# A change to a kernel

A Trainium2 kernel in raw Bass. Each change is traced through the code before it is run; then its result is given, and at the end why.

## The inputs

From the reference program:

~~~python
kernel_name = 'mk_adaln_attn_ffn_d1_seqx_r8_8e0554'
~~~

The reference program's inputs, by name, type and shape:

~~~text
x: float32 [32, 32, 512]
cond_128: float32 [32, 128]
fside_S_0: float32 [32]
L0_cond_W0: float32 [128, 128]
L0_cond_b0: float32 [128]
L0_cond_W1: float32 [128, 128]
L0_cond_b1: float32 [128]
L0_cond_W2: float32 [128, 8]
L0_cond_b2: float32 [8]
L0_cond_weight: float32 [8, 32, 32, 1]
L0_cond_bias_k: float32 [8, 32]
L0_attn_w1: float32 [512, 512]
L0_attn_w2: float32 [512, 512]
L0_attn_b2: float32 [512]
L0_attn_sparse_mask: float32 [512, 512]
L0_cond2_weight: float32 [32, 8, 9]
L0_cond2_c_weight: float32 [32, 128]
L0_ffn_W_org: float32 [512, 512]
L0_ffn_lora_down: float32 [8, 512, 64]
L0_ffn_lora_up: float32 [8, 64, 512]
L0_ffn_lora_keys: float32 [8, 128]
L0_ffn_Wq: float32 [128, 512]
~~~

## The kernel

This version passes the check below. Parts that the changes do not touch are left out, as marked.

~~~python
from contextlib import ExitStack
import concourse.bass as bass
from concourse import mybir
ALU = mybir.AluOpType
ACT = mybir.ActivationFunctionType
AX = mybir.AxisListType
F32 = mybir.dt.float32
F32R = mybir.dt.float32r
P = 128
B, C, L = 32, 32, 512
# ... lines 11 to 20 stand in the diff
BG = TG * BT
# ... lines 22 to 28 stand in the diff
    for name, n in parts:
        out[name] = (at, at + n)
        at += n
# ... lines 32 to 38 stand in the diff
            return ctx.enter_context(nc.sbuf_tensor(name, shape, dt))
        def sem(name):
            return ctx.enter_context(nc.semaphore(name))
        small_sb = sb("small_sb", [P, PACK_N])
        const_sb = sb("const_sb", [P, CONST_N])
        ones = sb("ones", [P, P])
# ... lines 45 to 51 stand in the diff
        w1_hi = sb("w1_hi", [P, Q, L], F32R)
        w1_lo = sb("w1_lo", [P, Q, L], F32R)
        w2_hi = sb("w2_hi", [P, Q, L], F32R)
        w2_lo = sb("w2_lo", [P, Q, L], F32R)
        mask_sb = sb("mask_sb", [P, Q, L])
        s32 = sb("s32", [P, 2, L])
# ... lines 58 to 60 left out
        x1 = sb("x1", [P, NT, L])
        cond32 = sb("cond32", [P, 2, Q, P])
# ... lines 63 to 66 left out
        down_hi = sb("down_hi", [P, Q, L], F32R)
        down_lo = sb("down_lo", [P, Q, L], F32R)
        ffn_hi = sb("ffn_hi", [P, Q, L], F32R)
# ... lines 70 to 80 stand in the diff
        h2 = sb("h2", [P, B])
        logits = sb("logits", [B, KC])
        att_max = sb("att_max", [B, 1])
        att_exp = sb("att_exp", [B, KC])
# ... lines 85 to 88 left out
        att_t = sb("att_t", [KC, B])
        zsum = sb("zsum", [P, Q, BG])
# ... lines 91 to 96 left out
        coef_rows = sb("coef_rows", [P, Q, BG])
        mix_prod = y_gelu[:, :, :].rearrange("p a b -> p (a b)").rearrange("p (t o k) -> p t o k", t=NT, k=KC)
        down_raw, ffn_raw, up_raw = w1_raw, w2_raw, w1_raw
        z32 = mask_sb[:, 0:2, :].rearrange("p a b -> p (a b)").rearrange("p (q n) -> p q n", q=Q)
        h32 = mask_sb[:, 2:4, :].rearrange("p a b -> p (a b)").rearrange("p (q n) -> p q n", q=Q)
# ... lines 102 to 107 stand in the diff
        def cpart(name, rows=P):
            a, b = CONST[name]
            return const_sb[0:rows, a:b]
        bank = [ctx.enter_context(nc.psum_tensor(f"bank{i}", [P, L], F32)) for i in range(8)]
# ... lines 112 to 118 stand in the diff
        att_t_ps, att_rows_ps = mlp_ps[0:KC, 96:96 + B], mlp_ps[:, 128:128 + NT * KC]
# ... lines 120 to 125 stand in the diff
        x_slot_in = [sem(f"x_slot_in{u}") for u in range(2)]
        w1_hi_ok, w1_lo_ok = sem("w1_hi_ok"), sem("w1_lo_ok")
        w2_hi_ok, w2_lo_ok = sem("w2_hi_ok"), sem("w2_lo_ok")
        ones_ok, zeros_ok = sem("ones_ok"), sem("zeros_ok")
        mlp_mm = sem("mlp_mm")
        gelus = sem("gelus")
        soft = sem("soft")
        att_exp_ok, att_mm = sem("att_exp_ok"), sem("att_mm")
        bias_terms, bias_mm, ctx_terms, ctx_mm = sem("bias_terms"), sem("bias_mm"), sem("ctx_terms"), sem("ctx_mm")
        ctx_ok, bias_ok, keys_mm, keys_ok, mix_ok = sem("ctx_ok"), sem("bias_ok"), sem("keys_mm"), sem("keys_ok"), sem("mix_ok")
        mix_step, mix_sums = sem("mix_step"), sem("mix_sums")
        s_mm, s_hi_ok, s_lo_ok = sem("s_mm"), sem("s_hi_ok"), sem("s_lo_ok")
        s_then_y = sem("s_then_y")
        split_hi, down_ok, ffn_ok, up_ok = sem("split_hi"), sem("down_ok"), sem("ffn_ok"), sem("up_ok")
# ... lines 140 to 146 stand in the diff
        base_mm, out_mm, out_ok, out_stored = sem("base_mm"), sem("out_mm"), sem("out_ok"), sem("out_stored")
        block = ctx.enter_context(nc.Block())
        @block.sync
        def _(sp):
            sp.dma_start(small_sb[:, :], small).then_inc(small_in, 16)
            for d in range(Q):
                sp.dma_start(w1_raw[:, d, :], attn_w1[d]).then_inc(w1_in[d], 16)
                sp.dma_start(w2_raw[:, d, :], attn_w2t[d]).then_inc(w2_in[d], 16)
                if d == 1:
                    sp.dma_start(const_sb[:, :], const).then_inc(const_in, 16)
                    sp.dma_start(kernels_sb[:, :, :], kernels_k).then_inc(kernels_in, 16)
            sp.dma_start(mask_sb[:, :, :], mask).then_inc(mask_in, 16)
            for u in range(2):
                sp.dma_start(x_slot[:, u, :], x[u]).then_inc(x_slot_in[u], 16)
# ... lines 161 to 200 stand in the diff
            def split(raw, hi, lo, done, before):
                for d in range(Q):
                    nc.gpsimd.tensor_copy(hi[:, d, :], raw[:, d, :]).then_inc(split_hi, 1)
                    pool.wait_ge(split_hi, before + d + 1)
                    nc.gpsimd.tensor_tensor(lo[:, d, :], raw[:, d, :], hi[:, d, :].bitcast(F32), ALU.subtract).then_inc(done, 1)
# ... lines 206 to 208 left out
            nc.gpsimd.tensor_tensor(mix_prod[:, NH:NT], att_rows[:, NH:NT, :].unsqueeze(2).broadcast_to([P, NH, C, KC]),
                                    kernels_sb[:, :, :].unsqueeze(1).broadcast_to([P, NH, C, KC]),
                                    ALU.mult).then_inc(mix_sums, 1)
            n, left = 1, KC // 2
            while left:
                pool.wait_ge(mix_sums, n)
                sums = mix_prod[:, NH:NT, :, 0:left] if left > 1 else mix_rows[:, NH:NT, :].unsqueeze(3)
                nc.gpsimd.tensor_tensor(sums, mix_prod[:, NH:NT, :, 0:left], mix_prod[:, NH:NT, :, left:2 * left],
# ... lines 217 to 239 stand in the diff
                nc.scalar.activation(table_dummy[:, n:n + 1], ones[0:1, 0:1], func)
            act.wait_ge(ones_ok, 1)
            load_table(ACT.Gelu, 0)
            def w1_part(d):
                act.wait_ge(w1_in[d], 16)
                nc.scalar.copy(w1_hi[:, d, :], w1_raw[:, d, :]).then_inc(w1_hi_ok, 1)
# ... lines 246 to 261 left out
            def hi_of_cond(t, u, slot_used):
                act.wait_ge(cond_biased, t + 1)
                if slot_used:
                    act.wait_ge(y_mm, t - 1)
                nc.scalar.copy(cond_hi_sb[:, u], cond32[:, u]).then_inc(cond_hi, 1)
            def gelu(t, u, used):
                act.wait_ge(s_then_y, t + Q + 1)
                act.wait_ge(mix_then_x1, used)
                nc.scalar.activation(gelu_sb[:, u, :], y32[:, u, :], ACT.Gelu).then_inc(gelus, 1)
            hi_of_s(0)
            hi_of_s(1)
            hi_of_cond(0, 0, False)
            hi_of_cond(1, 1, False)
# ... lines 275 to 286 stand in the diff
            def router_exps(g):
                act.wait_ge(router_step, g * 3 + 2)
                nc.scalar.activation(router_exp[:, :], router_ps[0:BG, 0:E], ACT.Exp, bias=router_bias[:, :],
                                     scale=ROUTER_SCALE, accum_out=router_sum[:, :]).then_inc(router_exp_ok, 1)
            def hi_of_h(g, slot_used):
                if slot_used:
                    act.wait_ge(out_mm, g * TG)
# ... lines 294 to 307 stand in the diff
                dve.wait_ge(w2_in[d], 16)
                nc.vector.tensor_copy(w2_hi[:, d, :], w2_raw[:, d, :]).then_inc(w2_hi_ok, 1)
                dve.wait_ge(w1_hi_ok, d + 1)
# ... lines 311 to 319 stand in the diff
            nc.vector.tensor_tensor(logits[:, :], logits_ps, part("b2", B), ALU.add).then_inc(soft, 1)
            dve.wait_ge(soft, 1)
            nc.vector.tensor_reduce(att_max[:, :], logits[:, :], AX.X, ALU.max).then_inc(soft, 1)
# ... lines 323 to 332 stand in the diff
            dve.wait_ge(soft, 4)
            nc.vector.tensor_scalar(att[:, :], att_exp[:, :], att_inv[:, 0:1], None, ALU.mult).then_inc(soft, 1)
            dve.wait_ge(soft, 5)
            dve.wait_ge(const_in, 16)
            nc.vector.tensor_tensor(att_tiles[:, :, :], att[:, :].unsqueeze(1).broadcast_to([B, NT, KC]),
                                    cpart("batch_tile", B).unsqueeze(2).broadcast_to([B, NT, KC]),
                                    ALU.mult).then_inc(soft, 1)
            w_parts(3)
# ... lines 341 to 349 stand in the diff
            dve.wait_ge(kernels_in, 16)
            nc.vector.tensor_tensor(mix_prod[:, 0:NH], att_rows[:, 0:NH, :].unsqueeze(2).broadcast_to([P, NH, C, KC]),
                                    kernels_sb[:, :, :].unsqueeze(1).broadcast_to([P, NH, C, KC]),
                                    ALU.mult).then_inc(mix_step, 1)
# ... lines 354 to 361 stand in the diff
                if slot_used:
                    dve.wait_ge(cond_hi, t - 1)
                bias = mix_bias[:, bass.ds(t, 1), :].broadcast_to([P, Q, P])
                nc.vector.tensor_tensor(cond32[:, u], cond_ps[u][:, :].rearrange("p (q n) -> p q n", q=Q),
                                        bias, ALU.add).then_inc(cond_biased, 1)
            def lo_of_cond(t, u, slot_used):
                dve.wait_ge(cond_hi, t + 1)
                if slot_used:
                    dve.wait_ge(y_mm, t - 1)
                nc.vector.tensor_tensor(cond_lo_sb[:, u], cond32[:, u], cond_hi_sb[:, u].bitcast(F32),
                                        ALU.subtract).then_inc(cond_lo, 1)
            def bias_y(t, u):
                dve.wait_ge(y_mm, t + 1)
                dve.wait_ge(gelus, t + 1)
                nc.vector.tensor_tensor(y32[:, u, :], y_ps[u][:, :], b2_sb[:, :], ALU.add).then_inc(s_then_y, 1)
            def residual(t, u):
                dve.wait_ge(gelus, t + 3)
                row = x1[:, bass.ds(t, 1), :].rearrange("p t l -> p (t l)")
                nc.vector.tensor_tensor(row, row, gelu_sb[:, u, :], ALU.add).then_inc(mix_then_x1, 1)
# ... lines 381 to 409 left out
            dve.wait_ge(b2_in, 16)
            dve.wait_ge(x1_in, 16)
# ... lines 412 to 437 stand in the diff
                nc.vector.tensor_tensor(z_lo_sb, z32, z_hi_sb.bitcast(F32), ALU.subtract).then_inc(z_lo, 1)
            def router(g):
                dve.wait_ge(router_mm, g + 1)
                nc.vector.tensor_reduce(router_max[:, :], router_ps[0:BG, 0:E], AX.X, ALU.max).then_inc(router_step, 1)
                dve.wait_ge(router_step, g * 3 + 1)
                nc.vector.tensor_scalar(router_bias[:, :], router_max[:, :], -ROUTER_SCALE, None, ALU.mult).then_inc(router_step, 1)
                dve.wait_ge(router_exp_ok, g + 1)
                nc.vector.reciprocal(router_inv[:, :], router_sum[:, :]).then_inc(router_step, 1)
                dve.wait_ge(router_step, g * 3 + 3)
                nc.vector.tensor_scalar(coef[:, :, :], router_exp[:, :].unsqueeze(2).broadcast_to([BG, E, R]), router_inv[:, 0:1], None, ALU.mult).then_inc(coef_ok, 1)
                dve.wait_ge(coef_mm, g + 1)
                nc.vector.tensor_copy(coef_rows[:, :, :], coef_ps.rearrange("p (q b) -> p q b", q=Q)).then_inc(coef_rows_ok, 1)
            def h_parts(g, slot_used):
                dve.wait_ge(coef_rows_ok, g + 1)
                for v in range(2):
# ... lines 453 to 461 stand in the diff
                    if slot_used and v == 0:
                        dve.wait_ge(out_mm, g * TG)
                    nc.vector.tensor_tensor(h_lo_sb[:, 2 * v:2 * v + 2], h32[:, 2 * v:2 * v + 2],
                                            h_hi_sb[:, 2 * v:2 * v + 2].bitcast(F32), ALU.subtract).then_inc(h_lo, 1)
            def result(g):
                for u in range(TG):
# ... lines 468 to 484 stand in the diff
            def three(dst, lhs_hi, lhs_lo, rhs_hi, rhs_lo, first, last):
                pe.matmul(dst, lhs_hi, rhs_hi, start=first, stop=False)
                pe.matmul(dst, lhs_hi, rhs_lo, start=False, stop=False)
                return pe.matmul(dst, lhs_lo, rhs_hi, start=False, stop=last)
# ... lines 489 to 493 left out
                    pe.wait_ge(s, d + 1)
            def cond(t, u, bank_used):
# ... lines 496 to 502 stand in the diff
                mm.then_inc(cond_mm, 1)
            def y(t, u, s_is_new=False):
                pe.wait_ge(cond_hi, t + 1)
                pe.wait_ge(cond_lo, t + 1)
                pe.wait_ge(s_then_y, t + Q - 1)
                for q in range(Q):
                    if s_is_new:
                        pe.wait_ge(s_hi_ok, q + 1)
                        pe.wait_ge(s_lo_ok, q + 1)
# ... lines 512 to 521 stand in the diff
            pe.wait_ge(ones_ok, 1)
            keep_warm(6)
            pe.wait_ge(small_in, 16)
            pe.matmul(h1_ps, part("w0"), part("emb_t"), start=True, stop=True).then_inc(mlp_mm, 1)
            keep_warm(2)
# ... lines 527 to 536 stand in the diff
                    s_part(q, d)
                if d == 0:
# ... lines 539 to 541 left out
                    pe.matmul(att_rows_ps, cpart("batch_rows", B), att_tiles[:, :, :].rearrange("b t k -> b (t k)"),
                              start=True, stop=True).then_inc(att_mm, 1)
            for q in range(Q):
                for d in range(2, Q):
                    if q == 0:
                        s_wait(d)
                    mm = s_part(q, d)
                mm.then_inc(s_mm, 1)
                if q == 0:
                    pe.wait_ge(bias_terms, 1)
                    pe.wait_ge(mix_step, 1)
                    for v in range(2):
                        mm = pe.matmul(bias_ps[v][:, :], ones[0:KC, :],
                                       mix_bias[0:KC, v * NT // 2:(v + 1) * NT // 2, :].rearrange("k t n -> k (t n)"),
                                       start=True, stop=True)
# ... lines 557 to 563 stand in the diff
            pe.wait_ge(bias_ok, 2)
            for q in range(Q):
                mm = pe.matmul(keys_ps[:, q * E:(q + 1) * E], wq_sb[:, q * P:(q + 1) * P], part("keys_t"), start=True, stop=True)
            mm.then_inc(keys_mm, 1)
            y(0, 0, True)
            pe.wait_ge(mix_then_x1, 1)
            with pe.Fori(0, NT // 2 - 1) as p:
                for k, u in ((p * 2 + 1, 1), (p * 2 + 2, 0)):
# ... lines 572 to 585 stand in the diff
                for q in range(Q):
                    mm = pe.matmul(router_ps[0:BG, 0:E], zsum[:, q, :], folded_keys[:, q, :], start=q == 0, stop=q == Q - 1)
                mm.then_inc(router_mm, 1)
            def h(g, bank_used):
                pe.wait_ge(z_hi, g + 1)
                pe.wait_ge(z_lo, g + 1)
                for c in range(Q):
                    if bank_used and c % 2 == 0:
                        pe.wait_ge(h_ok, g * 2 - 1 + c // 2)
                    for q in range(Q):
                        cols = slice(c * P, (c + 1) * P)
                        mm = three(h_ps[c // 2][:, (c % 2) * NTG:(c % 2 + 1) * NTG], down_hi[:, q, cols], down_lo[:, q, cols],
# ... lines 598 to 600 left out
            def coef_on_rows(g):
                pe.wait_ge(coef_ok, g + 1)
                for c in range(Q):
                    mm = pe.matmul(coef_ps[:, c * BG:(c + 1) * BG],
# ... lines 605 to 607 left out
            def base(g, bank_used):
                for u in range(TG):
                    if bank_used:
                        pe.wait_ge(out_ok, g * TG - TG + u + 1)
                    for q in range(Q):
                        rows = slice(u * P, (u + 1) * P)
                        mm = three(out_ps[u][:, :], z_hi_sb[:, q, rows], z_lo_sb[:, q, rows], ffn_hi[:, q, :], ffn_lo[:, q, :],
                                   q == 0, False)
                mm.then_inc(base_mm, 1)
            def delta(g):
                pe.wait_ge(h_hi, g * 2 + 2)
                pe.wait_ge(h_lo, g * 2 + 2)
                for u in range(TG):
                    for c in range(Q):
                        rows = slice(u * P, (u + 1) * P)
# ... lines 623 to 629 stand in the diff
            router_scores(0)
            pe.wait_ge(down_ok, Q)
            h(0, False)
            coef_on_rows(0)
            pe.wait_ge(ffn_ok, Q)
# ... lines 635 to 650 left out
            delta(NG - 1)
def kernel(**inputs):
    import numpy as np
    import concourse.bacc as bacc
# ... lines 655 to 661 stand in the diff
        full = np.zeros((P, v.shape[1]), v.dtype)
        full[:v.shape[0]] = v
        return full
    def repeat(v, rows=P):
        return np.repeat(v[None, :], rows, axis=0)
    f = np.float32
# ... lines 668 to 709 stand in the diff
    }
    arrays = {f"in_{k}": np.ascontiguousarray(v) for k, v in arrays.items()}
    nc = bacc.Bacc("TRN2", target_bir_lowering=False, num_devices=1)
    args = [nc.dram_tensor(k, v.shape, mybir.dt.from_np(v.dtype), kind="ExternalInput").ap() for k, v in arrays.items()]
# ... lines 714 to 718 stand in the diff
~~~

## The check

Each version is built for the chip and then run in the instruction-level simulator with its race detector on. The run must end, and the outputs must be finite and agree with the reference within bounds. A version can fail by a data race, a semaphore race, a deadlock, NaN or inf, wrong values, a read of memory that it has not written, or a refusal by the build. The simulator fills memory that was never written with NaN and refuses most reads of bytes that still belong to an earlier tile.

## Change 1, to the kernel above

~~~diff
--- before.py
+++ after.py
@@ -11,10 +11,13 @@
 NT = B * C // P
 BT = P // C
 Q = L // P
-M = L // Q
 KC, TAPS, GROUPS, PAD = 8, 9, 4, 4
 E, R = 8, 64
 HID = 128
+PG = C // GROUPS
+RP = P // PG
+M = L // RP
+EDGE = TAPS - 1 - PAD
 TG = 2
 NG = NT // TG
 NH = NT // 2
@@ -22,7 +25,7 @@
 NTG = TG * P
 ROUTER_SCALE = 1.0 / (C * float(P) ** 0.5)
 _PACK = [("emb_t", B), ("w0", HID), ("b0", 1), ("w1", HID), ("b1", 1), ("w2", KC), ("b2", KC),
-         ("keys_t", E), ("ctx_w_t", C), ("ctx_bias", C), ("bias_k", C)]
+         ("keys_t", E), ("ctx_w_t", C), ("ctx_bias", GROUPS), ("bias_k", C)]
 _CONST = [("eye", B), ("batch_rows", P), ("batch_tile", NT), ("own_block", BT)]
 def columns(parts):
     at, out = 0, {}
@@ -32,7 +35,7 @@
     return out, at
 PACK, PACK_N = columns(_PACK)
 CONST, CONST_N = columns(_CONST)
-def adaln_attn_ffn(nc, x, small, const, kernels_k, attn_w1, attn_w2t, mask, attn_b2, wq, conv_w,
+def adaln_attn_ffn(nc, x, small, const, kernels_k, attn_w1, attn_w2t, mask, attn_b2, wq, conv_w, edge_w,
                    ffn_w, lora_down, lora_up, out):
     with ExitStack() as ctx:
         def sb(name, shape, dt=F32):
@@ -45,7 +48,9 @@
         table_dummy = sb("table_dummy", [1, 3])
         kernels_sb = sb("kernels_sb", [P, C, KC])
         wq_sb = sb("wq_sb", [P, L])
-        conv_sb = sb("conv_sb", [P, 3, P])
+        conv_raw = sb("conv_raw", [P, 2, L])
+        conv_hi = sb("conv_hi", [P, 2, L], F32R)
+        conv_lo = sb("conv_lo", [P, 2, L], F32R)
         b2_sb = sb("b2_sb", [P, L])
         w1_raw = sb("w1_raw", [P, Q, L])
         w2_raw = sb("w2_raw", [P, Q, L])
@@ -70,11 +75,11 @@
         ffn_lo = sb("ffn_lo", [P, Q, L], F32R)
         up_hi = sb("up_hi", [P, Q, L], F32R)
         up_lo = sb("up_lo", [P, Q, L], F32R)
-        poly = sb("poly", [P, BG, M + 2])
-        mix = sb("mix", [P, NT, BT, C])
+        mix = sb("mix", [P, NT, C, BT])
         mix_rows = sb("mix_rows", [P, NT, C])
         mix_bias = sb("mix_bias", [P, NT, P])
-        ctx_rows = sb("ctx_rows", [P, NT, P])
+        ctx_w_rep = sb("ctx_w_rep", [P, GROUPS, RP, PG])
+        ctx_sb = sb("ctx_sb", [P, GROUPS, B])
         att_rows = sb("att_rows", [P, NT, KC])
         folded_keys = sb("folded_keys", [P, Q, E])
         h1 = sb("h1", [P, B])
@@ -102,6 +107,14 @@
         def operand(t):
             return t[:, 0:2, :].rearrange("p a b -> p (a b)").rearrange("p (q n) -> p q n", q=Q)
         z_hi_sb, z_lo_sb, h_hi_sb, h_lo_sb = map(operand, (w1_hi, w1_lo, w2_hi, w2_lo))
+        main32, z_nat = s32, cond32[:, :, :, :].rearrange("p a q n -> p (a q n)").rearrange("p (g b m) -> p g b m", g=GROUPS, m=M)
+        main_hi, main_lo, edge = w1_hi[:, 2:4, :], w1_lo[:, 2:4, :], w2_hi[:, 2:4, :]
+        ER = EDGE * PG
+        def edge_view(row, first):
+            return edge[row:row + ER].rearrange("p u (c m) -> p (u c) m", m=M)[:, :, first:first + M - 1]
+        def main_view(t, row, first):
+            return t[row:row + ER].rearrange("p u (c m) -> p (u c) m", m=M)[:, :, first:first + M - 1]
+        spilled = nc.dram_tensor("spilled", (NT, RP, P, M), F32, kind="Internal").ap()
         def part(name, rows=P):
             a, b = PACK[name]
             return small_sb[0:rows, a:b]
@@ -112,7 +125,8 @@
         s_ps = bank[0:4]
         y_ps, out_ps = bank[0:2], bank[0:2]
         z_ps = bank[2:4]
-        ctx_ps, cond_ps, h_ps = bank[4:6], bank[4:6], bank[4:6]
+        cond_ps, h_ps = bank[4:6], bank[4:6]
+        ctx_ps = bank[4][:, 0:GROUPS * B]
         bias_ps = bank[6:8]
         mlp_ps = router_ps = bank[6]
         h1_ps, h2_ps, logits_ps = mlp_ps[:, 0:B], mlp_ps[:, B:2 * B], mlp_ps[0:B, 2 * B:2 * B + KC]
@@ -120,6 +134,7 @@
         keys_ps = coef_ps = bank[7][:, 0:Q * E]
         small_in, const_in, kernels_in, wq_in = sem("small_in"), sem("const_in"), sem("kernels_in"), sem("wq_in")
         conv_in, b2_in, mask_in, x1_in = sem("conv_in"), sem("b2_in"), sem("mask_in"), sem("x1_in")
+        conv_w_ok = sem("conv_w_ok")
         w1_in = [sem(f"w1_in{d}") for d in range(Q)]
         w2_in = [sem(f"w2_in{d}") for d in range(Q)]
         down_in, ffn_in, up_in = sem("down_in"), sem("ffn_in"), sem("up_in")
@@ -140,7 +155,8 @@
         cond_mm, cond_biased, cond_hi, cond_lo = sem("cond_mm"), sem("cond_biased"), sem("cond_hi"), sem("cond_lo")
         y_mm = sem("y_mm")
         mix_then_x1 = sem("mix_then_x1")
-        poly_in, conv_mm, z_ok, z_hi, z_lo = sem("poly_in"), sem("conv_mm"), sem("z_ok"), sem("z_hi"), sem("z_lo")
+        spill_ok, main_in, prep_hi, prep_lo = sem("spill_ok"), sem("main_in"), sem("prep_hi"), sem("prep_lo")
+        conv_mm, z_ok, zt_ok, z_hi, z_lo = sem("conv_mm"), sem("z_ok"), sem("zt_ok"), sem("z_hi"), sem("z_lo")
         zsum_ok, router_mm, router_step, router_exp_ok = sem("zsum_ok"), sem("router_mm"), sem("router_step"), sem("router_exp_ok")
         coef_ok, coef_mm, coef_rows_ok = sem("coef_ok"), sem("coef_mm"), sem("coef_rows_ok")
         h_mm, h_ok, h_hi, h_lo = sem("h_mm"), sem("h_ok"), sem("h_hi"), sem("h_lo")
@@ -161,40 +177,52 @@
             sp.dma_start(b2_sb[:, :], attn_b2).then_inc(b2_in, 16)
             sp.dma_start(wq_sb[:, :], wq).then_inc(wq_in, 16)
             sp.dma_start(x1[:, :, :], x.rearrange("t p l -> p t l")).then_inc(x1_in, 16)
-            sp.dma_start(conv_sb[:, :, :], conv_w).then_inc(conv_in, 16)
+            sp.dma_start(conv_raw[:, 0, :], conv_w).then_inc(conv_in, 16)
+            sp.dma_start(conv_raw[:, 1, :], edge_w).then_inc(conv_in, 16)
             def load_slot(t, u):
                 sp.wait_ge(cond_mm, t - 1)
                 sp.dma_start(x_slot[:, u, :], x[bass.ds(t, 1)].rearrange("t p l -> (t p) l")).then_inc(x_slot_in[u], 16)
-            with sp.Fori(1, NT // 2) as q:
-                load_slot(q * 2, 0)
-                load_slot(q * 2 + 1, 1)
-            def regroup(g):
+            def spill(g):
                 sp.wait_ge(mix_then_x1, g * TG + TG + 1)
                 for u in range(TG):
-                    for b in range(BT):
-                        sp.dma_start(poly[:, u * BT + b, 1:M + 1],
-                                     x1[C * b:C * (b + 1), bass.ds(g * TG + u, 1), :].rearrange("i t (r m) -> i (t r) m", r=Q)
-                                     ).then_inc(poly_in, 16)
+                    t = g * TG + u
+                    sp.dma_start(spilled[bass.ds(t, 1)].rearrange("t r p m -> p (t r) m"),
+                                 x1[:, bass.ds(t, 1), :].rearrange("p t (r m) -> p (t r) m", r=RP)).then_inc(spill_ok, 16)
+            def regroup(g):
+                sp.wait_ge(spill_ok, g * TG * 16 + TG * 16)
+                for u in range(TG):
+                    t = g * TG + u
+                    sp.dma_start(main32[:, u, :], spilled[bass.ds(t, 1)].rearrange("t r (i c) m -> (t r i) (c m)", i=PG)
+                                 ).then_inc(main_in, 16)
             def store(t):
                 sp.wait_ge(out_ok, t + 1)
                 sp.dma_start(out[bass.ds(t, 1)].rearrange("t p l -> (t p) l"), x1[:, bass.ds(t, 1), :].rearrange("p t l -> p (t l)")).then_inc(out_stored, 16)
-            sp.wait_ge(zeros_ok, 2)
+            with sp.Fori(1, NT // 2 - 1) as q:
+                load_slot(q * 2, 0)
+                load_slot(q * 2 + 1, 1)
+            spill(0)
+            load_slot(NT - 2, 0)
+            sp.wait_ge(s_hi_ok, Q)
+            sp.wait_ge(s_lo_ok, Q)
             regroup(0)
-            sp.wait_ge(conv_mm, TG)
+            load_slot(NT - 1, 1)
+            spill(1)
+            sp.wait_ge(prep_hi, 3)
+            sp.wait_ge(prep_lo, 3)
             regroup(1)
-            with sp.Fori(1, NG - 1) as g:
-                sp.wait_ge(conv_mm, g * TG + TG)
-                regroup(g + 1)
-                store(g * TG - TG)
-                store(g * TG - TG + 1)
+            with sp.Fori(0, NG - 2) as g:
+                spill(g + 2)
+                sp.wait_ge(prep_hi, g * 3 + 6)
+                sp.wait_ge(prep_lo, g * 3 + 6)
+                regroup(g + 2)
+                store(g * TG)
+                store(g * TG + 1)
             for t in range(NT - 2 * TG, NT):
                 store(t)
             sp.wait_ge(out_stored, 16 * NT)
         @block.gpsimd
         def _(pool):
             nc.gpsimd.memset(ones[:, :], 1.0).then_inc(ones_ok, 1)
-            nc.gpsimd.memset(poly[:, :, 0:1], 0.0).then_inc(zeros_ok, 1)
-            nc.gpsimd.memset(poly[:, :, M + 1:M + 2], 0.0).then_inc(zeros_ok, 1)
             for d in range(Q):
                 pool.wait_ge(w2_hi_ok, d + 1)
                 nc.gpsimd.tensor_tensor(w2_lo[:, d, :], w2_raw[:, d, :], w2_hi[:, d, :].bitcast(F32), ALU.subtract).then_inc(w2_lo_ok, 1)
@@ -217,23 +245,32 @@
                                         ALU.add).then_inc(mix_sums, 1)
                 n, left = n + 1, left // 2
             pool.wait_ge(mix_sums, n)
-            nc.gpsimd.tensor_tensor(mix[:, NH:NT], mix_rows[:, NH:NT, :].unsqueeze(2).broadcast_to([P, NH, BT, C]),
-                                    cpart("own_block").unsqueeze(1).unsqueeze(3).broadcast_to([P, NH, BT, C]),
+            nc.gpsimd.tensor_tensor(mix[:, NH:NT], mix_rows[:, NH:NT, :].unsqueeze(3).broadcast_to([P, NH, C, BT]),
+                                    cpart("own_block").unsqueeze(1).unsqueeze(1).broadcast_to([P, NH, C, BT]),
                                     ALU.mult).then_inc(mix_then_x1, 1)
             pool.wait_ge(w1_hi_ok, Q)
             pool.wait_ge(w1_lo_ok, Q)
             pool.dma_start(down_raw[:, :, :], lora_down).then_inc(down_in, 16)
+            pool.wait_ge(conv_in, 32)
+            nc.gpsimd.tensor_copy(conv_hi[:, 0, :], conv_raw[:, 0, :]).then_inc(split_hi, 1)
+            nc.gpsimd.tensor_copy(conv_hi[:, 1, :], conv_raw[:, 1, :]).then_inc(split_hi, 1)
+            pool.wait_ge(split_hi, 2)
+            nc.gpsimd.tensor_tensor(conv_lo[:, 0, :], conv_raw[:, 0, :], conv_hi[:, 0, :].bitcast(F32), ALU.subtract).then_inc(conv_w_ok, 1)
+            nc.gpsimd.tensor_tensor(conv_lo[0:2 * ER, 1, :], conv_raw[0:2 * ER, 1, :], conv_hi[0:2 * ER, 1, :].bitcast(F32),
+                                    ALU.subtract).then_inc(conv_w_ok, 1)
+            pool.wait_ge(s_mm, Q)
+            nc.gpsimd.memset(edge.bitcast(F32), 0.0).then_inc(zeros_ok, 1)
             pool.wait_ge(down_in, 16)
             pool.wait_ge(w2_hi_ok, Q)
             pool.wait_ge(w2_lo_ok, Q)
             pool.dma_start(ffn_raw[:, :, :], ffn_w).then_inc(ffn_in, 16)
-            split(down_raw, down_hi, down_lo, down_ok, 0)
+            split(down_raw, down_hi, down_lo, down_ok, 2)
             pool.wait_ge(down_ok, Q)
             pool.dma_start(up_raw[:, :, :], lora_up).then_inc(up_in, 16)
             pool.wait_ge(ffn_in, 16)
-            split(ffn_raw, ffn_hi, ffn_lo, ffn_ok, Q)
+            split(ffn_raw, ffn_hi, ffn_lo, ffn_ok, Q + 2)
             pool.wait_ge(up_in, 16)
-            split(up_raw, up_hi, up_lo, up_ok, 2 * Q)
+            split(up_raw, up_hi, up_lo, up_ok, 2 * Q + 2)
         @block.scalar
         def _(act):
             def load_table(func, n):
@@ -275,12 +312,19 @@
             hi_of_s(2)
             hi_of_s(3)
             gelu(0, 0, 1)
-            with act.Fori(0, NT // 2 - 1) as q:
+            with act.Fori(0, NT // 2 - 2) as q:
                 for k, u in ((q * 2 + 1, 1), (q * 2 + 2, 0)):
                     hi_of_cond(k + 1, 1 - u, True)
                     gelu(k, u, k)
+            def prep(g, slot_used):
+                act.wait_ge(main_in, g * TG * 16 + TG * 16)
+                if slot_used:
+                    act.wait_ge(conv_mm, g * 2)
+                nc.scalar.copy(main_hi, main32[:, :, :]).then_inc(prep_hi, 1)
+                nc.scalar.copy(edge_view(0, 1), main_view(main32, P - ER, 0)).then_inc(prep_hi, 1)
+                nc.scalar.copy(edge_view(ER, 0), main_view(main32, 0, 1)).then_inc(prep_hi, 1)
             def hi_of_z(g, slot_used):
-                act.wait_ge(z_ok, g * TG + TG)
+                act.wait_ge(zt_ok, g * TG + TG)
                 if slot_used:
                     act.wait_ge(base_mm, g)
                 nc.scalar.copy(z_hi_sb, z32).then_inc(z_hi, 1)
@@ -294,14 +338,26 @@
                 for v in range(2):
                     act.wait_ge(h_ok, g * 2 + v + 1)
                     nc.scalar.copy(h_hi_sb[:, 2 * v:2 * v + 2], h32[:, 2 * v:2 * v + 2]).then_inc(h_hi, 1)
+            k = NT - 3
+            hi_of_cond(k + 1, 0, True)
+            gelu(k, 1, k)
+            act.wait_ge(zeros_ok, 1)
+            prep(0, False)
+            hi_of_cond(k + 2, 1, True)
+            gelu(k + 1, 0, k + 1)
             hi_of_z(0, False)
             gelu(NT - 1, 1, NT - 1)
             router_exps(0)
+            prep(1, True)
             hi_of_h(0, False)
-            with act.Fori(1, NG) as g:
+            with act.Fori(1, NG - 1) as g:
                 hi_of_z(g, True)
                 router_exps(g)
+                prep(g + 1, True)
                 hi_of_h(g, True)
+            hi_of_z(NG - 1, True)
+            router_exps(NG - 1)
+            hi_of_h(NG - 1, True)
         @block.vector
         def _(dve):
             def w_parts(d):
@@ -311,9 +367,9 @@
                 nc.vector.tensor_tensor(w1_lo[:, d, :], w1_raw[:, d, :], w1_hi[:, d, :].bitcast(F32),
                                         ALU.subtract).then_inc(w1_lo_ok, 1)
             dve.wait_ge(small_in, 16)
-            nc.vector.tensor_tensor(ctx_rows[:, :, :].rearrange("p t (b o) -> p (t b) o", o=C),
-                                    part("emb_t").unsqueeze(2).broadcast_to([P, B, C]),
-                                    part("ctx_w_t").unsqueeze(1).broadcast_to([P, B, C]), ALU.mult).then_inc(ctx_terms, 1)
+            nc.vector.tensor_copy(ctx_w_rep[:, :, :, :],
+                                  part("ctx_w_t").rearrange("p (g o) -> p g o", g=GROUPS).unsqueeze(2).broadcast_to([P, GROUPS, RP, PG])
+                                  ).then_inc(ctx_terms, 1)
             w_parts(0)
             w_parts(1)
             dve.wait_ge(mlp_mm, 3)
@@ -323,10 +379,8 @@
             dve.wait_ge(soft, 2)
             nc.vector.tensor_scalar(logits[:, :], logits[:, :], att_max[:, 0:1], None, ALU.subtract).then_inc(soft, 1)
             dve.wait_ge(ctx_mm, 1)
-            for v in range(2):
-                nc.vector.tensor_tensor(ctx_rows[:, v * NT // 2:(v + 1) * NT // 2, :].rearrange("p t (b o) -> p (t b) o", o=C),
-                                        ctx_ps[v][:, :].rearrange("p (b o) -> p b o", o=C),
-                                        part("ctx_bias").unsqueeze(1).broadcast_to([P, B // 2, C]), ALU.add).then_inc(ctx_ok, 1)
+            nc.vector.tensor_tensor(ctx_sb[:, :, :], ctx_ps.rearrange("p (g b) -> p g b", g=GROUPS),
+                                    part("ctx_bias").unsqueeze(2).broadcast_to([P, GROUPS, B]), ALU.add).then_inc(ctx_ok, 1)
             w_parts(2)
             dve.wait_ge(att_exp_ok, 1)
             nc.vector.reciprocal(att_inv[:, :], att_sum[:, :]).then_inc(soft, 1)
@@ -341,9 +395,9 @@
             dve.wait_ge(att_mm, 1)
             nc.vector.tensor_copy(att_t[:, :], att_t_ps).then_inc(soft, 1)
             dve.wait_ge(soft, 7)
-            nc.vector.tensor_tensor(mix_bias[0:KC].rearrange("k t (b o) -> k (t b) o", o=C),
-                                    att_t[:, :].unsqueeze(2).broadcast_to([KC, B, C]),
-                                    part("bias_k", KC).unsqueeze(1).broadcast_to([KC, B, C]),
+            nc.vector.tensor_tensor(mix_bias[0:KC].rearrange("k t (o b) -> k t o b", b=BT),
+                                    att_t[:, :].rearrange("k (t b) -> k t b", b=BT).unsqueeze(2).broadcast_to([KC, NT, C, BT]),
+                                    part("bias_k", KC).unsqueeze(1).unsqueeze(3).broadcast_to([KC, NT, C, BT]),
                                     ALU.mult).then_inc(bias_terms, 1)
             nc.vector.tensor_copy(att_rows[:, :, :], att_rows_ps.rearrange("p (t k) -> p t k", t=NT)).then_inc(mix_step, 1)
             dve.wait_ge(mix_step, 1)
@@ -354,8 +408,8 @@
             dve.wait_ge(mix_step, 2)
             nc.vector.tensor_reduce(mix_rows[:, 0:NH, :], mix_prod[:, 0:NH], AX.X, ALU.add).then_inc(mix_step, 1)
             dve.wait_ge(mix_step, 3)
-            nc.vector.tensor_tensor(mix[:, 0:NH], mix_rows[:, 0:NH, :].unsqueeze(2).broadcast_to([P, NH, BT, C]),
-                                    cpart("own_block").unsqueeze(1).unsqueeze(3).broadcast_to([P, NH, BT, C]),
+            nc.vector.tensor_tensor(mix[:, 0:NH], mix_rows[:, 0:NH, :].unsqueeze(3).broadcast_to([P, NH, C, BT]),
+                                    cpart("own_block").unsqueeze(1).unsqueeze(1).broadcast_to([P, NH, C, BT]),
                                     ALU.mult).then_inc(mix_ok, 1)
             def bias_cond(t, u, slot_used):
                 dve.wait_ge(cond_mm, t + 1)
@@ -412,26 +466,45 @@
             dve.wait_ge(mix_ok, 1)
             dve.wait_ge(mix_then_x1, 1)
             bias_y(0, 0)
-            with dve.Fori(0, NT // 2 - 1) as q:
-                for k, u in ((q * 2 + 1, 1), (q * 2 + 2, 0)):
-                    bias_cond(k + 1, 1 - u, True)
-                    residual(k - 1, 1 - u)
-                    lo_of_cond(k + 1, 1 - u, True)
-                    bias_y(k, u)
+            def step(k, u):
+                bias_cond(k + 1, 1 - u, True)
+                residual(k - 1, 1 - u)
+                lo_of_cond(k + 1, 1 - u, True)
+                bias_y(k, u)
+            def prep(g, slot_used):
+                dve.wait_ge(prep_hi, g * 3 + 1)
+                if slot_used:
+                    dve.wait_ge(conv_mm, g * 2)
+                nc.vector.tensor_tensor(main_lo, main32[:, :, :], main_hi.bitcast(F32), ALU.subtract).then_inc(prep_lo, 1)
+                dve.wait_ge(prep_lo, g * 3 + 1)
+                nc.vector.tensor_copy(edge_view(2 * ER, 1), main_view(main_lo, P - ER, 0).bitcast(F32)).then_inc(prep_lo, 1)
+                nc.vector.tensor_copy(edge_view(3 * ER, 0), main_view(main_lo, 0, 1).bitcast(F32)).then_inc(prep_lo, 1)
+            with dve.Fori(0, NT // 2 - 2) as q:
+                step(q * 2 + 1, 1)
+                step(q * 2 + 2, 0)
+            step(NT - 3, 1)
+            dve.wait_ge(zeros_ok, 1)
+            prep(0, False)
+            step(NT - 2, 0)
             residual(NT - 2, 0)
             def z_parts(g, slot_used):
+                for v in range(2):
+                    dve.wait_ge(conv_mm, g * 2 + v + 1)
+                    own = slice(2 * v, 2 * v + 2)
+                    nc.vector.tensor_tensor(z_nat[:, own], z_ps[v][:, :].rearrange("p (g b m) -> p g b m", g=2, m=M),
+                                            ctx_sb[:, own, bass.ds(g * BG, BG)].unsqueeze(3).broadcast_to([P, 2, BG, M]),
+                                            ALU.add).then_inc(z_ok, 1)
+                dve.wait_ge(z_ok, g * 2 + 2)
+                if slot_used:
+                    dve.wait_ge(z_hi, g)
                 for u in range(TG):
-                    dve.wait_ge(conv_mm, g * TG + u + 1)
-                    if slot_used and u == 0:
-                        dve.wait_ge(z_hi, g)
-                    rows = ctx_rows[:, bass.ds(g * TG + u, 1), :].rearrange("p t (b o) -> p (t b) o", o=C)
-                    nc.vector.tensor_tensor(z32[:, :, u * P:(u + 1) * P].rearrange("p q (b o) -> p b q o", o=C),
-                                            z_ps[u][:, :].rearrange("p (b q o) -> p b q o", b=BT, o=C),
-                                            rows.unsqueeze(2).broadcast_to([P, BT, Q, C]), ALU.add).then_inc(z_ok, 1)
-                dve.wait_ge(z_ok, g * TG + TG)
+                    nc.vector.transpose(z32[:, :, u * P:(u + 1) * P].rearrange("p q (o c) -> p c q o", o=PG),
+                                        z_nat[:, :, u * BT:(u + 1) * BT, :]).then_inc(zt_ok, 1)
+                dve.wait_ge(zt_ok, g * TG + TG)
                 if slot_used:
                     dve.wait_ge(router_mm, g)
-                nc.vector.tensor_reduce(zsum[:, :, :], z32.rearrange("p q (b o) -> p q b o", o=C), AX.X, ALU.add).then_inc(zsum_ok, 1)
+                nc.vector.tensor_reduce(zsum[:, :, :].rearrange("p q (u b) -> p (q u) b", u=TG),
+                                        z32.rearrange("p q (u o b) -> p (q u) b o", u=TG, b=BT), AX.X, ALU.add).then_inc(zsum_ok, 1)
                 dve.wait_ge(z_hi, g + 1)
                 if slot_used:
                     dve.wait_ge(base_mm, g)
@@ -453,9 +526,10 @@
                     dve.wait_ge(h_mm, g * 2 + v + 1)
                     if slot_used and v == 0:
                         dve.wait_ge(h_hi, g * 2)
-                    nc.vector.tensor_tensor(h32[:, 2 * v:2 * v + 2].rearrange("p q (b o) -> p q b o", o=C),
-                                            h_ps[v][:, :].rearrange("p (q b o) -> p q b o", q=2, o=C),
-                                            coef_rows[:, 2 * v:2 * v + 2, :].unsqueeze(3).broadcast_to([P, 2, BG, C]),
+                    nc.vector.tensor_tensor(h32[:, 2 * v:2 * v + 2].rearrange("p q (u o b) -> p (q u) o b", u=TG, b=BT),
+                                            h_ps[v][:, :].rearrange("p (q o b) -> p q o b", o=C, b=BT),
+                                            coef_rows[:, 2 * v:2 * v + 2, :].rearrange("p q (u b) -> p (q u) b", u=TG)
+                                            .unsqueeze(2).broadcast_to([P, 2 * TG, C, BT]),
                                             ALU.mult).then_inc(h_ok, 1)
                 for v in range(2):
                     dve.wait_ge(h_hi, g * 2 + v + 1)
@@ -468,17 +542,23 @@
                     dve.wait_ge(out_mm, g * TG + u + 1)
                     row = x1[:, bass.ds(g * TG + u, 1), :].rearrange("p t l -> p (t l)")
                     nc.vector.tensor_tensor(row, out_ps[u][:, :], row, ALU.add).then_inc(out_ok, 1)
-            dve.wait_ge(ctx_ok, 2)
+            dve.wait_ge(ctx_ok, 1)
             z_parts(0, False)
             bias_y(NT - 1, 1)
             residual(NT - 1, 1)
             router(0)
+            prep(1, True)
             h_parts(0, False)
-            with dve.Fori(0, NG - 1) as g:
-                z_parts(g + 1, True)
-                result(g)
-                router(g + 1)
-                h_parts(g + 1, True)
+            with dve.Fori(1, NG - 1) as g:
+                z_parts(g, True)
+                result(g - 1)
+                router(g)
+                prep(g + 1, True)
+                h_parts(g, True)
+            z_parts(NG - 1, True)
+            result(NG - 2)
+            router(NG - 1)
+            h_parts(NG - 1, True)
             result(NG - 1)
         @block.tensor
         def _(pe):
@@ -496,7 +576,7 @@
                 pe.wait_ge(x_slot_in[u], t * 8 - u * 8 + 16)
                 if bank_used:
                     pe.wait_ge(cond_biased, t - 1)
-                rhs = mix[:, bass.ds(t, 1)].rearrange("p t b o -> p (t b o)")
+                rhs = mix[:, bass.ds(t, 1)].rearrange("p t o b -> p (t o b)")
                 for q in range(Q):
                     mm = pe.matmul(cond_ps[u][:, q * P:(q + 1) * P], x_slot[:, u, q * P:(q + 1) * P], rhs,
                                    start=True, stop=True)
@@ -512,10 +592,6 @@
                     mm = three(y_ps[u][:, :], cond_hi_sb[:, u, q, :], cond_lo_sb[:, u, q, :], s_hi[:, q, :], s_lo[:, q, :],
                                q == 0, q == Q - 1)
                 mm.then_inc(y_mm, 1)
-            def context(v):
-                return pe.matmul(ctx_ps[v][:, :], ones[:, :],
-                                 ctx_rows[:, v * NT // 2:(v + 1) * NT // 2, :].rearrange("p t n -> p (t n)"),
-                                 start=True, stop=True)
             def keep_warm(n):
                 for _ in range(n):
                     pe.matmul(s_ps[0][:, 0:P], ones[:, :], ones[:, :], start=True, stop=True)
@@ -527,10 +603,12 @@
             pe.wait_ge(gelus, 1)
             pe.matmul(h2_ps, part("w1"), h1[:, :], start=True, stop=True).then_inc(mlp_mm, 1)
             pe.wait_ge(ctx_terms, 1)
-            context(0)
+            for g in range(GROUPS):
+                mm = pe.matmul(ctx_ps[:, g * B:(g + 1) * B], ctx_w_rep[:, g].rearrange("p r o -> p (r o)"), part("emb_t"),
+                               start=True, stop=True)
+            mm.then_inc(ctx_mm, 1)
             pe.wait_ge(gelus, 2)
             pe.matmul(logits_ps, h2[:, :], part("w2"), start=True, stop=True).then_inc(mlp_mm, 1)
-            context(1).then_inc(ctx_mm, 1)
             for d in range(2):
                 s_wait(d)
                 for q in range(Q):
@@ -557,7 +635,7 @@
                     mm.then_inc(bias_mm, 1)
                 if q == 1:
                     pe.wait_ge(mix_ok, 1)
-                    pe.wait_ge(ctx_ok, 2)
+                    pe.wait_ge(ctx_ok, 1)
                     cond(0, 0, False)
                     cond(1, 1, False)
             pe.wait_ge(wq_in, 16)
@@ -572,14 +650,20 @@
                     cond(k + 1, 1 - u, True)
                     y(k, u)
             def conv(g, bank_used):
-                pe.wait_ge(poly_in, (g + 1) * 16 * BG)
-                for u in range(TG):
+                pe.wait_ge(prep_hi, g * 3 + 3)
+                pe.wait_ge(prep_lo, g * 3 + 3)
+                for v in range(2):
                     if bank_used:
-                        pe.wait_ge(z_ok, g * TG - TG + u + 1)
-                    for b in range(BT):
-                        for shift in range(3):
-                            mm = pe.matmul(z_ps[u][:, b * P:(b + 1) * P], poly[:, u * BT + b, shift:shift + M],
-                                           conv_sb[:, shift, :], start=shift == 0, stop=shift == 2)
+                        pe.wait_ge(z_ok, g * 2 - 1 + v)
+                    for grp in (2 * v, 2 * v + 1):
+                        cols = slice(grp * P, (grp + 1) * P)
+                        dst = z_ps[v][:, (grp % 2) * NTG:(grp % 2 + 1) * NTG].rearrange("p (u n) -> p u n", u=TG)
+                        main_w, edge_w_hi, edge_w_lo = conv_hi[:, 0, cols], conv_hi[:, 1, cols], conv_lo[0:2 * ER, 1, cols]
+                        pe.matmul(dst, main_w, main_hi[:, :, cols], start=True, stop=False)
+                        pe.matmul(dst, main_w, main_lo[:, :, cols], start=False, stop=False)
+                        pe.matmul(dst, conv_lo[:, 0, cols], main_hi[:, :, cols], start=False, stop=False)
+                        pe.matmul(dst, edge_w_hi, edge[:, :, cols], start=False, stop=False)
+                        mm = pe.matmul(dst, edge_w_lo, edge[0:2 * ER, :, cols], start=False, stop=True)
                     mm.then_inc(conv_mm, 1)
             def router_scores(g):
                 pe.wait_ge(zsum_ok, g + 1)
@@ -623,7 +707,8 @@
                         mm = three(out_ps[u][:, :], h_hi_sb[:, c, rows], h_lo_sb[:, c, rows], up_hi[:, c, :], up_lo[:, c, :],
                                    False, c == Q - 1)
                     mm.then_inc(out_mm, 1)
-            pe.wait_ge(conv_in, 16)
+            pe.wait_ge(conv_w_ok, 2)
+            pe.wait_ge(s_then_y, Q)
             conv(0, False)
             y(NT - 1, 1)
             pe.wait_ge(keys_ok, 1)
@@ -655,7 +740,16 @@
     from concourse.bass_utils import run_bass_kernel_spmd
     a = {k: np.asarray(v) for k, v in inputs.items()}
     def phases(v):
-        return np.ascontiguousarray(np.swapaxes(v.reshape(*v.shape[:-1], M, Q), -1, -2)).reshape(v.shape)
+        return np.ascontiguousarray(np.swapaxes(v.reshape(*v.shape[:-1], M, RP), -1, -2)).reshape(v.shape)
+    def summed(v):
+        w = v.reshape(*v.shape[:-1], M, RP // Q, Q)
+        return np.ascontiguousarray(np.moveaxis(w, (-1, -2, -3), (-3, -2, -1))).reshape(v.shape)
+    def tile_rows(v):
+        w = v.reshape(NT, BT, GROUPS, PG, *v.shape[2:])
+        return np.ascontiguousarray(np.moveaxis(w, (3, 2, 1), (1, 2, 3))).reshape(NT, P, *v.shape[2:])
+    def channels(v, axis):
+        w = v.reshape(*v.shape[:axis], GROUPS, PG, *v.shape[axis + 1:])
+        return np.ascontiguousarray(np.swapaxes(w, axis, axis + 1)).reshape(v.shape)
     def chunks(v):
         return np.ascontiguousarray(v.reshape(Q, P, -1).transpose(1, 0, 2))
     def rows_of(v):
@@ -668,42 +762,47 @@
     small = {
         "emb_t": a["cond_128"].T, "w0": a["L0_cond_W0"], "b0": a["L0_cond_b0"][:, None], "w1": a["L0_cond_W1"],
         "b1": a["L0_cond_b1"][:, None], "w2": a["L0_cond_W2"], "b2": repeat(a["L0_cond_b2"]),
-        "keys_t": a["L0_ffn_lora_keys"].T, "ctx_w_t": a["L0_cond2_c_weight"].T, "ctx_bias": repeat(a["fside_S_0"]),
-        "bias_k": rows_of(a["L0_cond_bias_k"]),
+        "keys_t": a["L0_ffn_lora_keys"].T, "ctx_w_t": a["L0_cond2_c_weight"].T, "ctx_bias": np.tile(a["fside_S_0"].reshape(GROUPS, PG).T, (RP, 1)),
+        "bias_k": rows_of(channels(a["L0_cond_bias_k"], 1)),
     }
     p, b = np.arange(P), np.arange(B)
     const = {
         "eye": rows_of(np.eye(B, dtype=f)),
-        "batch_rows": rows_of((b[:, None] % BT == p[None, :] // C).astype(f)),
+        "batch_rows": rows_of((b[:, None] % BT == p[None, :] % BT).astype(f)),
         "batch_tile": rows_of((b[:, None] // BT == np.arange(NT)[None, :]).astype(f)),
-        "own_block": (p[:, None] // C == np.arange(BT)[None, :]).astype(f),
+        "own_block": (p[:, None] % BT == np.arange(BT)[None, :]).astype(f),
     }
     taps = a["L0_cond2_weight"]
-    conv_w = np.zeros((C, Q, 3, Q, C), taps.dtype)
-    per = C // GROUPS
-    for r in range(Q):
-        for s in range(Q):
-            for shift in range(3):
-                k = Q * (shift - 1) + r - s + PAD
-                if 0 <= k < TAPS:
-                    for grp in range(GROUPS):
-                        own = slice(grp * per, (grp + 1) * per)
-                        conv_w[own, r, shift, s, own] = taps[own, :, k].T
+    conv_w = np.zeros((RP, PG, GROUPS, RP, PG), taps.dtype)
+    sides = np.zeros((2, EDGE, PG, GROUPS, RP, PG), taps.dtype)
+    for grp in range(GROUPS):
+        own = taps[grp * PG:(grp + 1) * PG]
+        for s in range(RP):
+            for k in range(TAPS):
+                r = s + k - PAD
+                if r < 0:
+                    sides[0, r + EDGE, :, grp, s] = own[:, :, k].T
+                elif r >= RP:
+                    sides[1, r - RP, :, grp, s] = own[:, :, k].T
+                else:
+                    conv_w[r, :, grp, s] = own[:, :, k].T
+    sides = sides.reshape(2 * EDGE * PG, L)
     w2t = phases(np.ascontiguousarray(a["L0_attn_w2"].T))
     mask = phases(phases(a["L0_attn_sparse_mask"]).T.copy()).T
-    ffn_w = phases(phases(a["L0_ffn_W_org"]).T.copy())
-    down = phases(a["L0_ffn_lora_down"].transpose(0, 2, 1)).reshape(E * R, L).T
+    ffn_w = phases(summed(a["L0_ffn_W_org"]).T.copy())
+    down = summed(a["L0_ffn_lora_down"].transpose(0, 2, 1)).reshape(E * R, L).T
     arrays = {
-        "x": phases(a["x"]).reshape(NT, P, L),
+        "x": tile_rows(phases(a["x"])),
         "small": np.concatenate([small[n] for n, _ in _PACK], axis=1),
         "const": np.concatenate([const[n] for n, _ in _CONST], axis=1),
-        "kernels_k": np.tile(a["L0_cond_weight"][..., 0].transpose(2, 1, 0), (BT, 1, 1)),
+        "kernels_k": np.repeat(channels(channels(a["L0_cond_weight"][..., 0].transpose(2, 1, 0), 0), 1), BT, axis=0),
         "attn_w1": phases(a["L0_attn_w1"]).reshape(Q, P, L),
         "attn_w2t": w2t.reshape(Q, P, L),
         "mask": chunks(mask),
         "attn_b2": repeat(phases(a["L0_attn_b2"])),
-        "wq": phases(a["L0_ffn_Wq"]),
-        "conv_w": conv_w.reshape(P, 3, P),
+        "wq": summed(a["L0_ffn_Wq"]),
+        "conv_w": conv_w.reshape(P, L),
+        "edge_w": np.concatenate([sides, sides], axis=0),
         "ffn_w": chunks(ffn_w),
         "lora_down": chunks(down),
         "lora_up": chunks(phases(a["L0_ffn_lora_up"]).reshape(E * R, L)),
@@ -714,5 +813,5 @@
     out = nc.dram_tensor("out", (NT, P, L), F32, kind="ExternalOutput").ap()
     adaln_attn_ffn(nc, *args, out)
     r = run_bass_kernel_spmd(nc, [arrays], core_ids=[0])
-    got = r.results[0]["out"].reshape(B, C, Q, M)
-    return np.ascontiguousarray(got.swapaxes(-1, -2)).reshape(B, C, L)
+    got = r.results[0]["out"].reshape(NT, PG, GROUPS, BT, RP, M).transpose(0, 3, 2, 1, 5, 4)
+    return np.ascontiguousarray(got).reshape(B, C, L)
~~~

### Trace

1. Hunks in order.
- Constants: PG=8, RP=16, M=32, EDGE=4; NT=8, BT=4, TG=2, NG=4, BG=8, NTG=256.
- Buffers: `conv_sb`, `poly` and `ctx_rows` go; `conv_raw/hi/lo`, `ctx_w_rep`, `ctx_sb` and DRAM `spilled` arrive; `mix` is [P,NT,C,BT].
- Aliases: `main32`=`s32`, `z_nat`=`cond32`, `main_hi/lo`=`w1_hi/lo[:,2:4]`, `edge`=`w2_hi[:,2:4]`.
- PSUM: `ctx_ps` is 128 columns of bank 4; `z_ps` stays banks 2 and 3.
- Semaphores: `conv_w_ok`, `spill_ok`, `main_in`, `prep_hi`, `prep_lo`, `zt_ok`; `poly_in` goes.
- SP: `spill`/`regroup`, `load_slot` partly peeled. Pool: conv split, edge memset, split bases +2.
- ACT and DVE: `prep`, peeled loops, `z_parts` with transposes, new context and h layouts.
- PE: context and conv matmuls. Host: row, channel and column permutations.

2. Space. Added: 3 x 4096 + 2048 + 512 = 14848 B per partition. Removed: `conv_sb` 1536, `poly` 8 x 130 x 4 = 4160, `ctx_rows` 4096, and 28 pack columns at 112, which is 9904. Growth is 4944 B. Some declarations are left out, so the exact total cannot be formed; the printed ones give no overflow.

3. SP order. `Fori(1, 3)` loads tiles 2 to 5. `spill(0)` waits `mix_then_x1` 3, which is Pool's one plus residuals 0 and 1. Residual 1 belongs to step 2 and needs no tile beyond 3. Tile 6 follows and waits `cond_mm` 5, so `cond(4)` has released slot 0. `regroup(0)` waits for 32. Tile 7 follows, so slot 1 has four loads, matching `t * 8 - u * 8 + 16` = 64. `spill(1)` waits 5 (residual 3, step 4). The loop issues spills 2 and 3 with waits 7 and 9. Can a `spill_ok` wait be met by another pair? Spill g+1 is issued only after the wait for spill g; each wait equals everything issued (32, 64, 96, 128). It closes, as the Trainium skill's DMA page requires the full increment before data is reread.

4. DRAM mapping. The spill writes `spilled[t,r,p,m]` from x1's (r m). Regroup uses `"t r (i c) m -> (t r i) (c m)"`: i stride 512, r stride 4096 = 8 x 512, so the merge is regular and partition is r*8+i. The host row is i*16+grp*4+b, so c=(grp,b). Every byte of tile t is written before it is read.

5. `main32` lifetime. Are the old s32 reads done? `sp.wait_ge(s_hi_ok, Q)` and `sp.wait_ge(s_lo_ok, Q)` precede regroup(0). Later regroups wait `prep_hi` and `prep_lo` at 3, 6 and 9. Both incomplete DMAs share `main_in`, but its waits are 32, 64, 96 and 128, all issued. Closed.

6. Operand aliases. ACT's first `prep` follows `hi_of_s(3)` and `zeros_ok`, and Pool issues `memset(edge...)` only after `s_mm` reaches Q. Hence PE has finished the old w1 and w2 operands. DVE waits `prep_hi` 1 before reading `main_hi`; it also waits `zeros_ok`. Later preps wait `conv_mm` g*2, all matmuls of the preceding conv. `z_hi_sb` and `h_hi_sb` use slices 0:2 and do not overlap 2:4.

7. Edge rows, ER=32. ACT fills rows 0:32 at m 1..31 from main rows 96:128 at m 0..30, and rows 32:64 at m 0..30 from rows 0:32 at m 1..31. DVE fills 64:96 and 96:128 likewise from `main_lo`. Columns m=0 or m=31 remain zero from the memset on every group. Is it possible that DVE reads `main_lo` early? `dve.wait_ge(prep_lo, g * 3 + 1)` closes that. Partition starts are 0, 32, 64, 96.

8. Conv arithmetic. `sides[0, r+4]` names phases 12..15 at m-1, and `sides[1, r-16]` phases 0..3 at m+1, matching step 7. `edge_w` repeats the 64 rows for high and low parts; `edge_w_lo` meets only the high 64. Each group has one `start=True`, then additions, 2 x 128 columns. Does the second group in the bank clear the first? Its start clears the bits, not data, per the Trainium skill's PSUM page, and the first group is already finished. `conv_lo` rows above 64 in part 1 are unwritten but never read. `conv_w_ok` 2 follows Pool's `split_hi` 2 wait, covering `conv_hi`; splits start at 2, 6 and 10 correctly.

9. Bank reuse. conv(0) waits `s_then_y` Q, so the s reads of banks 2 and 3 are over. Conv g, half v waits `z_ok` g*2-1+v, which is half v of the previous group. Context uses bank 4, and `cond(0)` waits the single `ctx_ok`.

10. `z_nat`. Does ACT still read `cond32`? DVE's `lo_of_cond(7)` waited `cond_hi` 8 before z_parts(0). The two adds finish under `z_ok` g*2+2. Transpose input is 16 blocks of 32 m values; output order is c(16), q(4), o(8). Partition block j holds s=4j+q, so the result is z32[32j+m, q, o*16+c]. This is a 32x32 DVE transpose in SBUF, which the Trainium skill's VectorE page supports; it does not say whether differing operand shapes of equal size are accepted by the builder. `summed` orders l=m*16+4j+q as (q,j,m), agreeing. Overwriting z32 waits `z_hi` g; reduction waits both `zt_ok`.

11. Layout of the rest. mix columns are o*4+b, own block p%4, kernels repeated per channel four times, all matching `tile_rows`. `zsum` and h32 use (u o b) with o=32, b=4; coefficients broadcast along o. Context outputs are (r,o) rows by (group,batch) columns, and the bias tile agrees. Output axes (0,3,2,1,5,4) restore batch, channel and l.

12. Deadlock around the peel. ACT reaches prep(0) after gelu(5); DVE reaches it after bias_y(5), which feeds that gelu. PE's cond(7) and y(6) need no conv. After conv(0), ACT does hi_of_z(0) then gelu(7); DVE's z_lo waits only `z_hi`, then issues bias_y(7), while PE goes on to y(7). prep(1) needs spill(1), already satisfied, and router(0), fed by visible `coef_on_rows(0)`. Spills 2 and 3 need residuals 5 and 7, before the loops. ACT and DVE prep 1, {2,3} in loops, peeling group 3. PE's steady loop stands in left-out lines; nothing printed makes a cycle with it.

13. Forecast. No ordering or index fault was found. The riskiest access is the transpose from `z_nat` into `z32`, closed for order by `dve.wait_ge(z_ok, g * 2 + 2)` and `dve.wait_ge(z_hi, g)`, and for values by step 10. Remaining doubt is a build rule on its operand shapes or on the float32r memset. A pass is forecast.

Verdict before the run: it passes the check (chance of passing: 77 in 100).

### Result

The version passed the check.

## Why change 1 passed

A near version was refused by the build:

~~~text
AssertionError: memset: ap has dtype dt.float32r, which MEMSET cannot write (the compiler back end fails NEFF generation with NCC_IXCG864, an ISA check); memset a float32 bitcast of the access pattern instead, ap.bitcast(dt.float32), which fills it with the constant's float32 bits (a float32r matmul truncates the low 12 mantissa bits of whatever the tile holds)
  line 814, in kernel: adaln_attn_ffn(nc, *args, out)
  line 223, in adaln_attn_ffn: @block.gpsimd
  line 262, in _: nc.gpsimd.memset(edge, 0.0).then_inc(zeros_ok, 1)
~~~

From that version to this one:

~~~diff
--- before.py
+++ after.py
@@ -260,5 +260,5 @@
                                     ALU.subtract).then_inc(conv_w_ok, 1)
             pool.wait_ge(s_mm, Q)
-            nc.gpsimd.memset(edge, 0.0).then_inc(zeros_ok, 1)
+            nc.gpsimd.memset(edge.bitcast(F32), 0.0).then_inc(zeros_ok, 1)
             pool.wait_ge(down_in, 16)
             pool.wait_ge(w2_hi_ok, Q)
~~~

The easiest break is the new `edge` buffer. It aliases `w2_hi[:, 2:4, :]`, so it is float32r, and columns m=0 or m=31 of its row blocks are never filled by `edge_view`; they must be zero for the convolution's borders. The memset that supplies those zeros is `nc.gpsimd.memset(edge.bitcast(F32), 0.0).then_inc(zeros_ok, 1)`.

The near version wrote `memset(edge, 0.0)`. The message says the access pattern "has dtype dt.float32r, which MEMSET cannot write" and asks for a float32 bitcast. The rule comes from that message. The bitcast changes only the dtype through which the bytes are written. The constant 0.0 is all zero bits, so the truncation of the low 12 mantissa bits that the message mentions cannot alter it.

Order is kept by code: `pool.wait_ge(s_mm, Q)` holds the memset until the s matmuls have read `w2_hi`, and `act.wait_ge(zeros_ok, 1)` and `dve.wait_ge(zeros_ok, 1)` hold the first fills until it is done. Later groups rewrite only the same columns, after `conv_mm` reaches `g * 2`. The near version was refused by the build, so its kernel's values were not run.

The trace in hindsight. The forecast was right. Steps 6 and 7 decided the ordering and the zero columns, steps 8 and 10 the convolution and transpose values.

The trace quoted the memset as `memset(edge...)` and left "the float32r memset" as a doubt in step 13, although the printed operand is `edge.bitcast(F32)`, a float32 write; the near version's message settles it. The pass also settles the doubt about the operand shapes of `nc.vector.transpose` for build and simulator. The chip was not run. Step 12 rested partly on left-out lines for the PE's steady loop, and step 2 could not form a total.

To carry over. When a memset is moved onto a buffer that aliases a float32r tile, check the dtype of the access pattern it writes: by the build's message MEMSET needs a float32 bitcast there, besides the waits that order it against the tile's old readers.
